# A change to a kernel

A Trainium2 kernel in raw Bass. Each change is traced through the code before it is run; then its result is given, and at the end why.

## The inputs

The reference program's inputs, by name, type and shape:

~~~text
x: float32 [625, 1024]
src: int32 [10000]
dst: int32 [10000]
L0_gnn_W: float32 [1024, 1024]
L0_gnn_b: float32 [1024]
L0_ffn_lin0_w: float32 [1024, 1024]
L0_ffn_lin0_b: float32 [1024]
L0_ffn_swi1_w1: float32 [1024, 1024]
L0_ffn_swi1_b1: float32 [1024]
L0_ffn_swi1_w2: float32 [1024, 1024]
L0_ffn_swi1_b2: float32 [1024]
L0_ffn_gate_w: float32 [8, 1024]
L0_ffn_exp_w1: float32 [8, 1024, 1024]
L0_ffn_exp_w3: float32 [8, 1024, 1024]
L0_ffn_exp_w2: float32 [8, 1024, 1024]
L0_ffn_sh_w1: float32 [1024, 2048]
L0_ffn_sh_w3: float32 [1024, 2048]
L0_ffn_sh_w2: float32 [2048, 1024]
L0_ffn_lin1_w: float32 [1024, 1024]
L0_ffn_lin1_b: float32 [1024]
L0_ffn_swi2_w1: float32 [1024, 1024]
L0_ffn_swi2_b1: float32 [1024]
L0_ffn_swi2_w2: float32 [1024, 1024]
L0_ffn_swi2_b2: float32 [1024]
~~~

## The kernel

This version passes the check below. Parts that the changes do not touch are left out, as marked.

~~~python
import concourse.bass as bass
from concourse import mybir
from contextlib import ExitStack
T = 625
D = 1024
EDGES = 10000
EXPERTS = 8
TOP = 4
P = 128
KC = D // P
TT = 125
NT = T // TT
HT = 314
TP = 2 * HT
EC = EDGES // TT
GROUPS = (32, 32, 16)
CAP = 344
SLOT_TILES = [(0, P), (P, P), (2 * P, CAP - 2 * P)]
RING = 4
OV_SLOTS = P
OV_ROUNDS = -(-(T - CAP) // OV_SLOTS)
OV_ALL = OV_ROUNDS * OV_SLOTS
UNITS_UP = 2 * KC
UNITS_EXPERT = 3 * KC
U_GNN = 0
U_LIN0 = U_GNN + KC
U_SWI1 = U_LIN0 + KC
U_SHA = U_SWI1 + UNITS_UP
U_EXP = U_SHA + UNITS_EXPERT
U_SHB = U_EXP + EXPERTS * UNITS_EXPERT
U_LIN1 = U_SHB + UNITS_EXPERT
U_SWI2 = U_LIN1 + KC
UNITS = U_SWI2 + UNITS_UP
B_LIN0, B_S1A, B_S1B, B_LIN1, B_S2A, B_S2B = range(6)
def build(nc, x, src, dst, gnn_b, biases, gate, stream, out):
    f32 = mybir.dt.float32
    f32r = mybir.dt.float32r
    f16 = mybir.dt.float16
    bf16 = mybir.dt.bfloat16
    i32 = mybir.dt.int32
    u32 = mybir.dt.uint32
    ALU = mybir.AluOpType
    ACT = mybir.ActivationFunctionType
    AX = mybir.AxisListType
    h_rows_dram = nc.dram_tensor("h_rows_dram", (T, D), f32).ap()
    y_dram = nc.dram_tensor("y_dram", (EXPERTS * CAP, D), f32).ap()
    ov_dram = nc.dram_tensor("ov_dram", (EXPERTS * OV_ALL, D), f32).ap()
    x1_dram = nc.dram_tensor("x1_dram", (T, D), f32).ap()
    ctx = ExitStack()
    with ctx:
        def sb(name, shape, dt):
            return ctx.enter_context(nc.sbuf_tensor(name, shape, dt))
        def sem(name):
            return ctx.enter_context(nc.semaphore(name))
# ... lines 55 to 59 left out
        yrow = sb("yrow", [P, 3, D], f32)
        raw = sb("raw", [P, RING, D], f32)
        w_hi = sb("w_hi", [P, RING, D], f32r)
        w_lo = sb("w_lo", [P, RING, D], f32r)
        silu = sb("silu", [P, TP], f32)
        prod = sb("prod", [P, 2, TP], f32)
        ident = sb("ident", [P, P], f32)
        bias = sb("bias", [P, 6, KC], f32)
        stats = sb("stats", [P, NT, KC, 6], f32)
        sums = sb("sums", [P, 3, NT], f32)
        mv = sb("mv", [P, NT, 2], f32)
        rstd = sb("rstd", [P, NT], f32)
        dis = sb("dis", [P, NT], f32)
        brow = sb("brow", [P, NT], f32)
        ones = sb("ones", [P, 2], f32)
        lg = sb("lg", [P, NT, EXPERTS], f32)
        score = sb("score", [P, NT, EXPERTS], f32)
        rank = sb("rank", [P, NT, EXPERTS], f32)
        mask = sb("mask", [P, NT, EXPERTS], f32)
        mask16 = sb("mask16", [P, NT, EXPERTS], f16)
        slot = sb("slot", [P, NT, EXPERTS], f32)
        ykey = sb("ykey", [P, NT, EXPERTS], f32)
        pick = sb("pick", [P, NT, EXPERTS], f32)
        col1 = sb("col1", [P, NT], f32)
        top_row = sb("top_row", [P, TOP, NT], f32)
        top_idx = sb("top_idx", [P, TOP, NT], u32)
        top_w = sb("top_w", [P, TOP, NT], f32)
        used = sb("used", [P, EXPERTS], f32)
        most = sb("most", [P, 1], f32)
        most_i = sb("most_i", [P, 1], i32)
        ov_idx = sb("ov_idx", [P, TOP, NT], u32)
        ov_w = sb("ov_w", [P, TOP, NT], f32)
        tok_id = sb("tok_id", [P, NT], f16)
        slot_tok = sb("slot_tok", [P, EXPERTS * 3], u32)
        now_tok = sb("now_tok", [P, 3], u32)
        acc = ctx.enter_context(nc.psum_tensor("acc", [P, 8, 512], f32))
        TPB = 4
        def hl(t, n, w):
            return [t[:, s, 0:n * w].rearrange("p (k w) -> p k w", w=w) for s in range(2)]
        a_hi, a_lo = hl(act_a, KC, TP)
        b_hi, b_lo = hl(act_b, KC, TP)
        e_hi, e_lo = hl(act_x, KC, CAP)
        g_hi, g_lo = hl(act_b, KC, CAP)
        xs_hi, xs_lo = hl(act_a, NT, D)
        c_hi, c_lo = hl(act_x, NT, TP)
        counts = gath[:, 0:NT * TP].rearrange("p (i w) -> p i w", w=TP)
        grow = gath[:, 0:3 * D].rearrange("p (s d) -> p s d", d=D)
        gate_raw = gath[:, 0:D]
        gate_hi = act_x[:, 0, 0:D]
        gate_lo = act_x[:, 1, 0:D]
        logits_t = gath[0:EXPERTS, D:D + TP]
        yr = yrow[:, :, :].rearrange("p s d -> p (s d)")
        scratch16 = yr.bitcast(bf16)
        OHR = 4
        oh_dst = scratch16[:, 0:OHR * 626].rearrange("p (s w) -> p s w", w=626)
        oh_src = scratch16[:, OHR * 626:OHR * 626 + OHR * HT].rearrange("p (s w) -> p s w", w=HT)
        onehot = yr.bitcast(f16)[:, 0:2 * NT * CAP].rearrange("p (e i c) -> p e i c", e=2, i=NT)
        iota = yr.bitcast(f16)[:, 3776:3776 + TP]
        tri = yr.bitcast(f16)[:, 4416:4416 + TT]
        full16 = yr.bitcast(f16)[:, 4544:4544 + P]
        lower = yr[:, 2336:2336 + 64].rearrange("p (e j) -> p e j", j=EXPERTS)
        cmp_gt = yr[:, 2400:2400 + 320].rearrange("p (i e j) -> p i e j", i=NT, e=EXPERTS)
        cmp_eq = yr[:, 2720:2720 + 320].rearrange("p (i e j) -> p i e j", i=NT, e=EXPERTS)
        pw = prod[:, :, :].rearrange("p s w -> p (s w)")
        dst_f = pw[:, 0:EC]
        src_f = pw[:, EC:2 * EC]
        src_m = pw[:, 2 * EC:3 * EC]
        src_v = pw[:, 3 * EC:4 * EC]
        idx_i = pw[:, 4 * EC:6 * EC].bitcast(i32)
        upper_i = silu[:, 0:HT].bitcast(i32)
        lower_c = silu[:, HT:2 * HT]
        zeros = pw[:, 800:800 + HT // 2].bitcast(bf16)
        gnn_bb = yr[:, 0:D]
        def acc_dense(s):
            return acc[:, 2 * s:2 * s + 2, 0:HT]
        def halves(t):
            return t.rearrange("p (h n) -> p h n", h=2)
        def back_slot(k):
            return grow[0:TT, k, :] if k < 3 else yrow[0:TT, 0, :]
        def sum_slot(i):
            return yrow[0:TT, 1 + i % 2, :]
        def count_bank(g, i):
            return (NT * g + i) % 8
        def ysum(m):
            return rows[:, :, :].rearrange("p i d -> p (i d)")[:, m * TP:(m + 1) * TP]
        raw_loaded = [sem(f"raw_loaded{s}") for s in range(RING)]
        hi_split = sem("hi_split")
        lo_split = sem("lo_split")
        unit_done = sem("unit_done")
        const_ready = sem("const_ready")
        ident_zero = sem("ident_zero")
        tri_set = sem("tri_set")
        idx_loaded = sem("idx_loaded")
        x_loaded = sem("x_loaded")
        small_loaded = sem("small_loaded")
        onehot_ready = sem("onehot_ready")
        onehot_used = sem("onehot_used")
        counts_done = sem("counts_done")
        counts_read = sem("counts_read")
        banks_read = sem("banks_read")
        gnn_b_loaded = sem("gnn_b_loaded")
# ... lines 161 to 190 left out
        dve_chain = sem("dve_chain")
        chain = [dve_chain, 0]
        out_saved = sem("out_saved")
        class Stage:
            def __init__(self, name, base):
                self.base = base
                self.silu = sem(name + "_silu")
                self.prod = sem(name + "_prod")
                self.hi = sem(name + "_hi")
                self.lo = sem(name + "_lo")
# ... lines 201 to 223 left out
        routed = sem("routed")
# ... lines 225 to 249 left out
        OVS = RING - 1
# ... lines 251 to 277 left out
        def fullest(eng):
            eng.wait_ge(routed, 1)
            return eng.value_load(most_i[0:1, 0:1], min_val=0, max_val=T)
        block = ctx.enter_context(nc.Block())
        @block.sync
        def _(sp):
            sp.dma_start(idx_i[0:TT, 0:EC], dst).then_inc(idx_loaded, 16)
            sp.dma_start(idx_i[0:TT, EC:2 * EC], src).then_inc(idx_loaded, 16)
            sp.dma_start(rows[0:TT, :, :], x.rearrange("(i p) d -> p i d", p=TT)).then_inc(x_loaded, 16)
            for s in range(RING):
# ... lines 288 to 296 left out
        def arrived(eng, u, off):
            s = off % RING
            if isinstance(u, int):
                eng.wait_ge(raw_loaded[s], 16 * ((u + off) // RING + 1))
                if u + off >= RING:
                    eng.wait_ge(unit_done, u + off - RING + 1)
            else:
                eng.wait_ge(raw_loaded[s], u * (16 // RING) + 16 * (off // RING + 1))
                eng.wait_ge(unit_done, u + (off - RING + 1))
            return s
        def split_hi(u, off):
            s = arrived(nc.scalar, u, off)
            nc.scalar.activation(w_hi[:, s, :], raw[:, s, :], ACT.Copy).then_inc(hi_split, 1)
        def split_lo(u, off):
            s = arrived(nc.gpsimd, u, off)
            if isinstance(u, int):
                nc.gpsimd.wait_ge(hi_split, u + off + 1)
            else:
                nc.gpsimd.wait_ge(hi_split, u + (off + 1))
            nc.gpsimd.tensor_tensor(w_lo[:, s, :], raw[:, s, :], w_hi[:, s, :].bitcast(f32),
                                    ALU.subtract).then_inc(lo_split, 1)
        @block.gpsimd
        def _(pool):
            pool.iota(iota[:, :], [[1, TP]], base=0, channel_multiplier=0,
                      allow_small_or_imprecise_dtypes=True).then_inc(const_ready, 1)
            pool.iota(tok_id[:, :], [[TT, NT]], base=0, channel_multiplier=1,
                      allow_small_or_imprecise_dtypes=True).then_inc(const_ready, 1)
            pool.memset(zeros[:, :], 0.0).then_inc(const_ready, 1)
            pool.memset(ones[:, :], 1.0).then_inc(const_ready, 1)
            pool.memset(ident[:, :], 0.0).then_inc(ident_zero, 1)
            pool.wait_ge(ident_zero, 1)
            pool.affine_select(out=ident[:, :], in_=ident[:, :], compare_op=ALU.not_equal, fill=1.0, base=0,
# ... lines 329 to 335 left out
            pool.memset(tri[0:TT, :], 1.0).then_inc(tri_set, 1)
            pool.memset(full16[:, :], 1.0).then_inc(tri_set, 1)
            pool.memset(lower[:, :, :], 1.0).then_inc(tri_set, 1)
            pool.wait_ge(tri_set, 3)
# ... lines 340 to 346 left out
            def gather(e):
                pool.tensor_copy(now_tok[:, :], slot_tok[:, bass.ds(3 * e, 3)]).then_inc(now_ready, 1)
                pool.wait_ge(h_saved, 16)
                pool.wait_ge(now_ready, e + 1)
                pool.sem_inc(gather_go, 1)
                for n, (c0, cn) in enumerate(SLOT_TILES):
                    pool.indirect_dma_start(out=grow[0:cn, n, :], out_offset=None, in_=h_rows_dram,
                                            in_offset=bass.IndirectOffsetOnAxis(ap=now_tok[0:cn, n:n + 1], axis=0)
                                            ).then_inc(gathered, 16)
            for j in range(UNITS_EXPERT):
                if j == 12:
                    pool.wait_ge(routed, 1)
                    pool.wait_ge(tok_copied, 1)
                    pool.wait_ge(ln_tp, 2 * NT)
# ... lines 361 to 363 left out
            def save_y(e):
                pool.wait_ge(y_copied, e * KC + KC)
                pool.sem_inc(save_go, 1)
                for n, (c0, cn) in enumerate(SLOT_TILES):
                    pool.dma_start(y_dram[bass.ds(e * CAP + c0, cn), :],
                                   yrow[0:cn, n, :]).then_inc(y_saved, 16)
# ... lines 370 to 383 left out
            with pool.If(fullest(pool) > CAP):
                pool.wait_ge(y_saved, 16 * 3 * EXPERTS)
                pool.wait_ge(xe_tp, EXPERTS * KC)
                pool.iota(ov_iota, [[1, OV_ALL]], base=CAP, channel_multiplier=0,
                          allow_small_or_imprecise_dtypes=True).then_inc(ov_ready, 1)
                with pool.Fori(0, OV_ROUNDS) as c:
                    with pool.Fori(0, EXPERTS) as e:
# ... lines 391 to 428 left out
        def _(act):
# ... lines 430 to 447 left out
            for i in range(NT):
                act.wait_ge(counts_read, i + 1)
                act.activation(c_hi[0:TT, i, :], counts[0:TT, i, :], ACT.Copy).then_inc(counts_hi, 1)
            act.dma_start(gnn_bb[0:TT, :], gnn_b.partition_broadcast(TT)).then_inc(gnn_b_loaded, 16)
            act.wait_ge(deg_done, 1)
# ... lines 453 to 481 left out
            def linear_hi(st, o_hi, b):
                for m in range(KC):
                    split_hi(st.base, m + 3)
                    act.wait_ge(unit_done, st.base + m + 1)
                    act.activation(halves(o_hi[:, m, :]), acc_dense(m % 2), ACT.Identity,
                                   bias=bias[:, b, m:m + 1]).then_inc(st.hi, 1)
            def gated_pair(st, m, o_hi, b, last=False):
                if st.base + 2 * m + 3 < UNITS:
                    split_hi(st.base, 2 * m + 3)
                act.wait_ge(unit_done, st.base + 2 * m + 1)
                if m >= 1:
                    act.wait_ge(st.prod, m)
                kw = {} if b is None else {"bias": bias[:, b, m:m + 1]}
                act.activation(halves(silu[:, :]), acc_dense(0), ACT.Silu, **kw).then_inc(st.silu, 1)
                if st.base + 2 * m + 4 < UNITS:
                    split_hi(st.base, 2 * m + 4)
# ... lines 498 to 512 left out
            def expert_in_hi(e, m):
                act.wait_ge(xe_tp, e * KC + (m + 1))
                act.activation(e_hi[:, m, :], acc[:, TPB + 2 + m % 2, 0:CAP], ACT.Copy).then_inc(xe_hi, 1)
            for m in range(KC):
                split_hi(U_SHA + UNITS_UP, m + 3)
                act.wait_ge(unit_done, U_SHA + UNITS_UP + m + 1)
                if m == 0:
                    act.wait_ge(h_saved, 16)
                act.activation(halves(ysum(m)), acc_dense(m % 2), ACT.Copy).then_inc(sha_y, 1)
                expert_in_hi(0, m)
            def expert(e, nxt):
                base = e * UNITS_EXPERT + U_EXP
                for m in range(KC):
                    split_hi(base, 2 * m + 3)
                    act.wait_ge(unit_done, base + (2 * m + 1))
                    if m >= 1:
                        act.wait_ge(exp.prod, e * KC + m)
                    act.activation(silu[:, 0:CAP], acc[:, 2 * m % 4, 0:CAP], ACT.Silu).then_inc(exp.silu, 1)
                    split_hi(base, 2 * m + 4)
                    act.wait_ge(exp.prod, e * KC + (m + 1))
                    act.activation(g_hi[:, m, :], prod[:, m % 2, 0:CAP], ACT.Copy).then_inc(exp.hi, 1)
                for m in range(KC):
                    split_hi(base, UNITS_UP + m + 3)
                    act.wait_ge(unit_done, base + (UNITS_UP + m + 1))
                    if m >= 2:
                        act.wait_ge(y_tp, e * KC + (m - 1))
                    act.activation(prod[:, m % 2, 0:CAP], acc[:, m % 4, 0:CAP], ACT.Copy).then_inc(yt_copied, 1)
                    if nxt:
                        expert_in_hi(e + 1, m)
# ... lines 542 to 544 left out
            with act.If(fullest(act) > CAP):
                act.wait_ge(y_tp, EXPERTS * KC)
                with act.Fori(0, OV_ROUNDS) as c:
                    with act.Fori(0, EXPERTS) as e:
                        n = c * EXPERTS + e
                        def load_unit(j, count):
                            act.dma_start(ov_raw, stream[bass.ds(e * UNITS_EXPERT + U_EXP + j, 1), :, :]
                                          .rearrange("u p n -> (u p) n")).then_inc(ov_loaded, 16)
                            act.wait_ge(ov_loaded, count * 16 + 16)
                            act.activation(w_hi[:, OVS, :], ov_raw, ACT.Copy).then_inc(ov_hi, 1)
                            act.wait_ge(ov_unit, count + 1)
# ... lines 556 to 560 left out
                        with act.Fori(0, KC) as m:
                            load_unit(m * 2, n * UNITS_EXPERT + m * 2)
                            load_unit(m * 2 + 1, n * UNITS_EXPERT + m * 2 + 1)
                            act.activation(silu[:, 0:OV_SLOTS], acc[:, 0, 0:OV_SLOTS], ACT.Silu).then_inc(ov_silu, 1)
                            act.wait_ge(ov_prod, n * KC + m + 1)
                            act.activation(g_hi[:, bass.ds(m, 1), 0:OV_SLOTS].rearrange("p m t -> p (m t)"),
# ... lines 567 to 592 left out
        def _(dve):
            def link(ins):
                chain[1] += 1
                ins.then_inc(chain[0], 1)
                dve.wait_ge(chain[0], chain[1])
            dve.wait_ge(idx_loaded, 32)
            dve.tensor_copy(dst_f[0:TT, :], idx_i[0:TT, 0:EC])
            link(dve.tensor_copy(src_f[0:TT, :], idx_i[0:TT, EC:2 * EC]))
            link(dve.tensor_scalar(src_v[0:TT, :], src_f[0:TT, :], float(HT), None, ALU.is_ge))
            link(dve.scalar_tensor_tensor(out=src_m[0:TT, :], in0=src_v[0:TT, :], scalar=-float(HT),
                                          in1=src_f[0:TT, :], op0=ALU.mult, op1=ALU.add))
            link(dve.tensor_scalar(src_v[0:TT, :], src_v[0:TT, :], 4095.0, 1.0, ALU.mult, ALU.add))
            dve.wait_ge(const_ready, 6)
            def onehots(j, s):
                dve.tensor_scalar(oh_dst[0:TT, s, 0:T], iota[0:TT, 0:T], dst_f[0:TT, j], None, ALU.is_equal)
                dve.tensor_scalar(oh_src[0:TT, s, :], iota[0:TT, 0:HT], src_m[0:TT, j], src_v[0:TT, j],
                                  ALU.is_equal, ALU.mult).then_inc(onehot_ready, 1)
            def iteration(it):
                for s in range(OHR):
                    if isinstance(it, int):
                        if it >= 1:
                            dve.wait_ge(onehot_used, it * OHR + s + 1 - OHR)
                        onehots(slice(it * OHR + s, it * OHR + s + 1), s)
                    else:
                        dve.wait_ge(onehot_used, it * OHR + (s + 1 - OHR))
                        onehots(bass.ds(it * OHR + s, 1), s)
            def decode(g, i):
                if i == 0:
                    dve.wait_ge(counts_done, g + 1)
                v = acc[0:TT, count_bank(g, i), 0:HT]
                low, high = counts[0:TT, i, 0:HT], counts[0:TT, i, HT:TP]
                link(dve.tensor_scalar(upper_i[0:TT, :], v, 1.0 / 4096, -0.5 + 2.0 ** -13, ALU.mult, ALU.add))
                if g == 0:
                    dve.scalar_tensor_tensor(out=low, in0=upper_i[0:TT, :], scalar=-4096.0, in1=v,
                                             op0=ALU.mult, op1=ALU.add).then_inc(banks_read, 1)
                    link(dve.tensor_copy(high, upper_i[0:TT, :]))
                else:
                    dve.scalar_tensor_tensor(out=lower_c[0:TT, :], in0=upper_i[0:TT, :], scalar=-4096.0,
                                             in1=v, op0=ALU.mult, op1=ALU.add).then_inc(banks_read, 1)
                    dve.wait_ge(banks_read, NT * g + i + 1)
                    dve.tensor_tensor(low, low, lower_c[0:TT, :], ALU.add)
                    link(dve.tensor_tensor(high, high, upper_i[0:TT, :], ALU.add))
                if g == len(GROUPS) - 1:
                    own = counts[0:TT, i, i * TT:(i + 1) * TT]
                    dve.tensor_tensor(own, own, ident[0:TT, 0:TT], ALU.add).then_inc(counts_read, 1)
            iteration(0)
            with dve.Fori(1, GROUPS[0] // OHR) as it:
                iteration(it)
            at = GROUPS[0] // OHR
            for g in range(1, len(GROUPS)):
                iteration(at)
                decode(g - 1, 0)
                decode(g - 1, 1)
                for i in range(2, NT):
                    iteration(at + i - 1)
                    decode(g - 1, i)
                done, at = at + NT - 1, at + GROUPS[g] // OHR
                if g == 1:
                    dve.wait_ge(squares_ready, 1)
                    dve.tensor_scalar(mv[0:TT, :, 1], sums[0:TT, 1, :], 1.0 / D, 1e-5, ALU.mult,
                                      ALU.add).then_inc(var_ready, 1)
                if done < at:
                    with dve.Fori(done, at) as it:
                        iteration(it)
                if g == 1:
                    dve.wait_ge(root_ready, 1)
                    link(dve.reciprocal(rstd[0:TT, :], rstd[0:TT, :]))
                    dve.tensor_tensor(sums[0:TT, 2, :], sums[0:TT, 0, :], rstd[0:TT, :],
                                      ALU.mult).then_inc(shift_ready, 1)
            for i in range(NT):
                decode(len(GROUPS) - 1, i)
            for i in range(NT):
                dve.wait_ge(counts_hi, i + 1)
                dve.tensor_tensor(c_lo[0:TT, i, :], counts[0:TT, i, :], c_hi[0:TT, i, :].bitcast(f32),
                                  ALU.subtract).then_inc(counts_lo, 1)
            dve.wait_ge(deg_root, 1)
# ... lines 669 to 693 left out
            def tp_tokens(pair, i):
                b = TPB + 2 * pair + (i == 4)
                return acc[0:TT, b, (i % 4) * P:(i % 4) * P + P]
            last_stat = [None]
            def block_stats(m):
                dve.wait_ge(gnn_x1, m + 1)
                for i in range(NT):
                    last_stat[0] = dve.bn_stats(stats[0:TT, i, m, :], rows[0:TT, i, m * P:(m + 1) * P])
# ... lines 702 to 714 left out
            link(a)
            dve.tensor_scalar(mv[0:TT, :, 1], mv[0:TT, :, 1], 1e-5, None, ALU.add).then_inc(ln_var, 1)
            dve.wait_ge(ln_root, 1)
            link(dve.reciprocal(rstd[0:TT, :], rstd[0:TT, :]))
            def ln_low(i):
                for q in range(2):
                    dve.wait_ge(ln_hi, 2 * i + q + 1)
                    o = slice(4 * q, 4 * q + 4), slice(i * TT, (i + 1) * TT)
                    dve.tensor_tensor(a_lo[:, o[0], o[1]],
                                      acc[:, TPB + (2 * i + q) % 4, 0:4 * TT].rearrange("p (k t) -> p k t", k=4),
                                      a_hi[:, o[0], o[1]].bitcast(f32), ALU.subtract).then_inc(ln_lo, 1)
            for i in range(NT):
                if i >= 3:
                    dve.wait_ge(ln_tp, 2 * (i - 2))
                dve.tensor_scalar(grow[0:TT, i % 3, :], rows[0:TT, i, :], mv[0:TT, i, 0:1], rstd[0:TT, i:i + 1],
                                  ALU.subtract, ALU.mult).then_inc(ln_rows, 1)
                if i >= 1:
                    ln_low(i - 1)
            ln_low(NT - 1)
            def linear_lo(st, o_hi, o_lo, b):
                for m in range(KC):
                    dve.wait_ge(st.hi, m + 1)
                    dve.scalar_tensor_tensor(out=halves(o_lo[:, m, :]), in0=acc_dense(m % 2),
                                             scalar=bias[:, b, m:m + 1], in1=halves(o_hi[:, m, :].bitcast(f32)),
                                             op0=ALU.add, op1=ALU.subtract).then_inc(st.lo, 1)
            def gated_pair(st, m, o_hi, o_lo, b, tp=None):
                dve.wait_ge(unit_done, st.base + 2 * m + 2)
                dve.wait_ge(st.silu, m + 1)
                if tp is not None and m >= 2:
                    dve.wait_ge(tp, m - 1)
                if b is None:
                    dve.tensor_tensor(halves(prod[:, m % 2, :]), acc_dense(1), halves(silu[:, :]),
                                      ALU.mult).then_inc(st.prod, 1)
                else:
                    dve.scalar_tensor_tensor(out=halves(prod[:, m % 2, :]), in0=acc_dense(1),
                                             scalar=bias[:, b, m:m + 1], in1=halves(silu[:, :]),
                                             op0=ALU.add, op1=ALU.mult).then_inc(st.prod, 1)
                if o_lo is not None:
                    dve.wait_ge(st.hi, m + 1)
# ... lines 754 to 758 left out
            def h_rows(m):
                dve.wait_ge(h_tp, m + 1)
                if m == 0:
                    dve.wait_ge(x1_saved, 16)
                dve.tensor_copy(rows[0:TT, 0:4, m * P:(m + 1) * P],
                                acc[0:TT, TPB + 2 * (m % 2), :].rearrange("p (i d) -> p i d", d=P))
                dve.tensor_copy(rows[0:TT, 4, m * P:(m + 1) * P], tp_tokens(m % 2, 4)).then_inc(h_copied, 1)
# ... lines 766 to 770 left out
            def bc(ap, axis):
                return ap.unsqueeze(axis)
            def route_scores():
# ... lines 774 to 778 left out
                dve.wait_ge(exped, 1)
                link(dve.tensor_reduce(col1[0:TT, :], score[0:TT, :, :], AX.X, ALU.add))
                link(dve.reciprocal(col1[0:TT, :], col1[0:TT, :]))
                link(dve.tensor_tensor(score[0:TT, :, :], score[0:TT, :, :],
                                       col1[0:TT, :].unsqueeze(2).to_broadcast([TT, NT, EXPERTS]), ALU.mult))
                sj = score[0:TT, :, :].unsqueeze(2).to_broadcast([TT, NT, EXPERTS, EXPERTS])
                se = score[0:TT, :, :].unsqueeze(3).to_broadcast([TT, NT, EXPERTS, EXPERTS])
                dve.wait_ge(tri_set, 5)
                dve.tensor_tensor(cmp_gt[0:TT], sj, se, ALU.is_gt)
                link(dve.tensor_tensor(cmp_eq[0:TT], sj, se, ALU.is_equal))
                link(dve.tensor_tensor(cmp_eq[0:TT], cmp_eq[0:TT],
                                       lower[0:TT].unsqueeze(1).to_broadcast([TT, NT, EXPERTS, EXPERTS]), ALU.mult))
                link(dve.tensor_tensor(cmp_gt[0:TT], cmp_gt[0:TT], cmp_eq[0:TT], ALU.add))
                link(dve.tensor_reduce(rank[0:TT, :, :], cmp_gt[0:TT], AX.X, ALU.add))
                dve.tensor_scalar(mask[0:TT, :, :], rank[0:TT, :, :], float(TOP), None, ALU.is_lt)
                dve.tensor_scalar(mask16[0:TT, :, :], rank[0:TT, :, :], float(TOP), None,
                                  ALU.is_lt).then_inc(mask_ready, 1)
            def picks(rows_of, weights_of, to_rows, to_weights):
                for k in range(TOP):
                    for what, to in ((rows_of, to_rows), (weights_of, to_weights)):
                        link(dve.scalar_tensor_tensor(out=pick[0:TT, :, :], in0=rank[0:TT, :, :], scalar=float(k),
                                                      in1=what[0:TT, :, :], op0=ALU.is_equal, op1=ALU.mult))
                        link(dve.tensor_reduce(to[0:TT, k, :], pick[0:TT, :, :], AX.X, ALU.add))
            def route_slots():
                dve.wait_ge(slots_done, 1)
                pos = acc[0:TT, TPB + 1, 0:NT * EXPERTS].rearrange("p (i e) -> p i e", e=EXPERTS)
                tot = acc[0:TT, TPB + 1, NT * EXPERTS:(NT + 1) * EXPERTS]
                link(dve.tensor_reduce(most[0:TT, :], tot, AX.X, ALU.max))
                link(dve.tensor_copy(most_i[0:TT, :], most[0:TT, :]))
                link(dve.scalar_tensor_tensor(out=slot[0:TT, :, :], in0=pos, scalar=1.0, in1=mask[0:TT, :, :],
                                              op0=ALU.add, op1=ALU.mult))
                link(dve.tensor_scalar(slot[0:TT, :, :], slot[0:TT, :, :], -1.0, None, ALU.add))
                link(dve.tensor_tensor(score[0:TT, :, :], score[0:TT, :, :], mask[0:TT, :, :], ALU.mult))
                link(dve.tensor_reduce(col1[0:TT, :], score[0:TT, :, :], AX.X, ALU.add))
                link(dve.reciprocal(col1[0:TT, :], col1[0:TT, :]))
                link(dve.tensor_tensor(score[0:TT, :, :], score[0:TT, :, :],
                                       col1[0:TT, :].unsqueeze(2).to_broadcast([TT, NT, EXPERTS]), ALU.mult))
                link(dve.scalar_tensor_tensor(out=lg[0:TT, :, :], in0=pos, scalar=float(CAP), in1=score[0:TT, :, :],
                                              op0=ALU.is_lt, op1=ALU.mult))
                for e in range(EXPERTS):
                    last = dve.tensor_scalar(ykey[0:TT, :, e], pos[:, :, e], float(CAP - 1), float(e * CAP),
                                             ALU.min, ALU.add)
                link(last)
                picks(ykey, lg, top_row, top_w)
                dve.tensor_copy(top_idx[0:TT, :, :], top_row[0:TT, :, :]).then_inc(routed, 1)
            def slot_onehots(q):
                if q >= 1:
                    dve.wait_ge(tok_done, q)
                for e in range(2):
                    for i in range(NT):
                        last = dve.tensor_scalar(onehot[0:TT, e, i, :], iota[0:TT, 0:CAP],
                                                 slot[0:TT, i, 2 * q + e:2 * q + e + 1], None, ALU.is_equal)
                last.then_inc(oh_ready, 1)
            def token_lists(q):
                dve.wait_ge(tok_done, q + 1)
                for e in range(2):
                    t = acc[:, TPB + 2, 4 * e:4 * e + 3]
                    c = 3 * (2 * q + e)
                    dve.tensor_copy(slot_tok[:, c:c + 2], t[:, 0:2])
                    last = dve.tensor_copy(slot_tok[0:CAP - 2 * P, c + 2:c + 3], t[0:CAP - 2 * P, 2:3])
                last.then_inc(tok_copied, 1)
            for m in range(KC):
                gated_pair(sha, m, b_hi, b_lo, None)
                if m == 0:
                    dve.wait_ge(logits_summed, 1)
                    dve.tensor_copy(halves(logits_t), acc[0:EXPERTS, TPB:TPB + 2, 0:HT]).then_inc(logits_copied, 1)
                if m == 1:
                    route_scores()
# ... lines 847 to 853 left out
            def expert_in_lo(e, m):
                dve.wait_ge(xe_hi, e * KC + (m + 1))
                dve.tensor_tensor(e_lo[:, m, :], acc[:, TPB + 2 + m % 2, 0:CAP], e_hi[:, m, :].bitcast(f32),
                                  ALU.subtract).then_inc(xe_lo, 1)
            for m in range(KC):
                expert_in_lo(0, m)
            def y_rows(e, m):
                dve.wait_ge(y_tp, e * KC + (m + 1))
                b = acc[:, TPB + m % 2, :]
                cn = CAP - 2 * P
                dve.tensor_copy(yrow[:, 0:2, m * P:(m + 1) * P], b[:, 0:2 * P].rearrange("p (s d) -> p s d", d=P))
                dve.tensor_copy(yrow[0:cn, 2, m * P:(m + 1) * P], b[0:cn, 2 * P:3 * P]).then_inc(y_copied, 1)
            def expert(e, nxt, prev=True):
                base = e * UNITS_EXPERT + U_EXP
                for m in range(KC):
                    dve.wait_ge(unit_done, base + (2 * m + 2))
                    dve.wait_ge(exp.silu, e * KC + (m + 1))
                    dve.tensor_tensor(prod[:, m % 2, 0:CAP], acc[:, (2 * m + 1) % 4, 0:CAP], silu[:, 0:CAP],
                                      ALU.mult).then_inc(exp.prod, 1)
                    dve.wait_ge(exp.hi, e * KC + (m + 1))
                    dve.tensor_tensor(g_lo[:, m, :], prod[:, m % 2, 0:CAP], g_hi[:, m, :].bitcast(f32),
                                      ALU.subtract).then_inc(exp.lo, 1)
                if prev:
                    dve.wait_ge(y_saved, e * (16 * 3))
                for m in range(KC):
                    if m >= 1:
                        y_rows(e, m - 1)
                    if nxt:
                        expert_in_lo(e + 1, m)
                y_rows(e, KC - 1)
# ... lines 884 to 887 left out
            def add_back(i):
                for k in range(TOP):
                    dve.wait_ge(back[k], 16 * (i + 1))
                    w = top_w[0:TT, k, i:i + 1]
                    if k == 0:
                        if i >= 2:
                            dve.wait_ge(sum_tp, 2 * (i - 1))
                        dve.tensor_scalar(sum_slot(i), back_slot(k), w, None, ALU.mult).then_inc(back_used, 1)
                    else:
                        dve.wait_ge(back_used, TOP * i + k)
                        dve.scalar_tensor_tensor(out=sum_slot(i), in0=back_slot(k), scalar=w,
                                                 in1=sum_slot(i), op0=ALU.mult,
                                                 op1=ALU.add).then_inc(back_used, 1)
            ys = rows[:, :, :].rearrange("p i d -> p (i d)")[:, 0:KC * TP].rearrange("p (k t) -> p k t", t=TP)
            def add_tile(i):
                for q in range(2):
                    dve.wait_ge(sum_tp, 2 * i + q + 1)
                    add_to_sum(TPB + q, i, q, sum_used)
            def add_to_sum(bank, i, q, done):
                y = ys[:, 4 * q:4 * q + 4, i * TT:(i + 1) * TT]
                return dve.tensor_tensor(y, y, acc[:, bank, 0:4 * TT].rearrange("p (k t) -> p k t", t=TT),
                                         ALU.add).then_inc(done, 1)
            with dve.If(fullest(dve) > CAP):
                main_chain = chain[:]
                chain[:] = [ov_chain, 0]
                dve.wait_ge(ov_ready, 1)
                with dve.Fori(0, OV_ROUNDS) as c:
                    with dve.Fori(0, EXPERTS) as e:
                        n = c * EXPERTS + e
                        def low_part(count):
                            dve.wait_ge(ov_hi, count + 1)
                            dve.tensor_tensor(w_lo[:, OVS, :], ov_raw, w_hi[:, OVS, :].bitcast(f32),
                                              ALU.subtract).then_inc(ov_lo, 1)
# ... lines 921 to 933 left out
                        with dve.Fori(0, KC) as m:
# ... lines 935 to 938 left out
                            dve.tensor_tensor(prod[:, 0, 0:OV_SLOTS], acc[:, 1, 0:OV_SLOTS], silu[:, 0:OV_SLOTS],
                                              ALU.mult).then_inc(ov_prod, 1)
                            dve.wait_ge(ov_ghi, n * KC + m + 1)
                            at = [t[:, bass.ds(m, 1), 0:OV_SLOTS].rearrange("p m t -> p (m t)")
# ... lines 943 to 945 left out
                        with dve.Fori(0, KC) as m:
                            low_part(n * UNITS_EXPERT + m + UNITS_UP)
                            dve.wait_ge(ov_yx, n * KC + m + 1)
                            dve.tensor_copy(ov_out[:, bass.ds(m * P, P)], acc[:, TPB + 3, 0:P]).then_inc(ov_y, 1)
                for e in range(EXPERTS):
                    last = dve.tensor_scalar(ykey[0:TT, :, e], slot[0:TT, :, e], float(-CAP), 0.0, ALU.add, ALU.max)
# ... lines 952 to 959 left out
                for n in range(NT * TOP):
# ... lines 961 to 963 left out
                    if k == 0:
                        dve.tensor_scalar(ov_out[0:TT, :], ov_in[0:TT, :], w, None, ALU.mult).then_inc(ov_used, 1)
                    else:
                        dve.wait_ge(ov_used, n)
                        dve.scalar_tensor_tensor(out=ov_out[0:TT, :], in0=ov_in[0:TT, :], scalar=w,
                                                 in1=ov_out[0:TT, :], op0=ALU.mult, op1=ALU.add).then_inc(ov_used, 1)
                    if k == TOP - 1:
                        for q in range(2):
# ... lines 972 to 981 left out
            for m in range(KC):
                dve.wait_ge(unit_done, U_SHB + UNITS_UP + m + 1)
                if m == 0:
                    dve.wait_ge(sum_used, 2 * NT)
                dve.tensor_tensor(halves(prod[:, m % 2, :]), acc_dense(m % 2), halves(ysum(m)),
                                  ALU.add).then_inc(shb_sum, 1)
                dve.wait_ge(shb_dhi, m + 1)
                dve.tensor_tensor(a_lo[:, m, :], prod[:, m % 2, :], a_hi[:, m, :].bitcast(f32),
                                  ALU.subtract).then_inc(shb_dlo, 1)
            linear_lo(lin1, b_hi, b_lo, B_LIN1)
            def out_rows(m):
                dve.wait_ge(o_tp, m + 1)
                if m == 0:
                    dve.wait_ge(x1_back, 16)
                r = rows[0:TT, 0:4, m * P:(m + 1) * P]
                dve.tensor_tensor(r, acc[0:TT, TPB + 2 * (m % 2), :].rearrange("p (i d) -> p i d", d=P), r, ALU.add)
                r = rows[0:TT, 4, m * P:(m + 1) * P]
                dve.tensor_tensor(r, tp_tokens(m % 2, 4), r, ALU.add).then_inc(o_rows, 1)
            for m in range(KC):
                gated_pair(swi2, m, None, None, B_S2B, o_tp)
# ... lines 1002 to 1005 left out
        def _(pe):
# ... lines 1007 to 1025 left out
            def column_sums(bank, rhs, done):
                for r in range(NT):
                    for i in range(NT):
                        last = pe.matmul(acc[0:TT, bank, r:r + 1], counts[0:TT, i, r * TT:(r + 1) * TT], rhs(i),
                                         start=(i == 0), stop=(i == NT - 1))
                last.then_inc(done, 1)
            pe.wait_ge(counts_read, NT)
            column_sums(0, lambda i: ones[0:TT, 0:1], deg_done)
            pe.wait_ge(dis_ready, 1)
            column_sums(7, lambda i: dis[0:TT, i:i + 1], sums_done)
            def products(outs, hi, lo, x_hi, x_lo, first, last):
                for w, xs_ in ((hi, x_hi), (hi, x_lo), (lo, x_hi)):
                    for h, o in enumerate(outs):
                        ins = pe.matmul(o, w, xs_[h], start=(first and w is hi and xs_ is x_hi),
                                        stop=(last and w is lo))
                return ins
            for m in range(KC):
# ... lines 1043 to 1052 left out
                last.then_inc(z_done, 1)
            def unit(u, off, x_hi, x_lo, banks, width, ready=None):
                s = off % RING
                if isinstance(u, int):
                    pe.wait_ge(hi_split, u + off + 1)
                    pe.wait_ge(lo_split, u + off + 1)
                else:
                    pe.wait_ge(hi_split, u + (off + 1))
                    pe.wait_ge(lo_split, u + (off + 1))
                outs = [acc[:, b, 0:width] for b in banks]
                for k in range(KC):
                    if ready is not None:
                        ready(k)
                    xx = [[t[:, k, h * width:(h + 1) * width] for h in range(len(banks))] for t in (x_hi, x_lo)]
                    last = products(outs, w_hi[:, s, k * P:(k + 1) * P], w_lo[:, s, k * P:(k + 1) * P],
                                    xx[0], xx[1], k == 0, k == KC - 1)
                last.then_inc(unit_done, 1)
            def dense(u, off, x_hi, x_lo, ready=None):
                unit(u, off, x_hi, x_lo, (2 * (off % 2), 2 * (off % 2) + 1), HT, ready)
            def both(hi, lo):
                def ready(k):
                    pe.wait_ge(hi, k + 1)
                    pe.wait_ge(lo, k + 1)
                return ready
            def to_rows(src_t, pair, done):
                for i in range(NT):
                    b = TPB + 2 * pair + (i == 4)
                    last = pe.transpose(acc[0:TT, b, (i % 4) * P:(i % 4) * P + P],
                                        src_t[:, i * TT:(i + 1) * TT], ident[:, :])
                last.then_inc(done, 1)
            def gnn_turn(m):
                pe.wait_ge(gnn_copy, m + 1)
                if m >= 2:
                    pe.wait_ge(gnn_x1, m - 1)
                to_rows(prod[:, m % 2, :], m % 2, gnn_tp)
# ... lines 1088 to 1111 left out
            def linear(st, x_hi, x_lo, first_ready, freed):
                for m in range(KC):
                    if m >= 2:
                        pe.wait_ge(st.lo, m - 1)
                    elif m == 0:
                        freed()
                    dense(st.base, m, x_hi, x_lo, first_ready if m == 0 else None)
            def gated(st, x_hi, x_lo, first_ready, after=None, freed=None):
                for m in range(KC):
                    if m >= 1:
                        pe.wait_ge(st.silu, m)
                    elif freed is not None:
                        freed()
                    dense(st.base, 2 * m, x_hi, x_lo, first_ready if m == 0 else None)
                    if m >= 1:
                        pe.wait_ge(st.prod, m)
                    dense(st.base, 2 * m + 1, x_hi, x_lo)
                    if after is not None:
                        after(m)
# ... lines 1131 to 1134 left out
            def h_turn(m):
                pe.wait_ge(swi1.prod, m + 1)
                if m >= 2:
                    pe.wait_ge(h_copied, m - 1)
                to_rows(prod[:, m % 2, :], m % 2, h_tp)
# ... lines 1140 to 1179 left out
            def expert_in(e, m):
                if isinstance(e, int):
                    if m == 0:
                        pe.wait_ge(gathered, 16 * 3 * (e + 1))
                else:
                    if m == 0:
                        pe.wait_ge(gathered, e * (16 * 3) + 16 * 3)
                if m >= 2:
                    pe.wait_ge(xe_lo, e * KC + (m - 1))
                for n, (c0, cn) in enumerate(SLOT_TILES):
                    last = pe.transpose(acc[:, TPB + 2 + m % 2, c0:c0 + cn], grow[0:cn, n, m * P:(m + 1) * P],
                                        ident[0:cn, 0:cn])
                last.then_inc(xe_tp, 1)
            for m in range(KC):
                if m >= 2:
                    pe.wait_ge(sha_y, m - 1)
                elif m == 0:
                    pe.wait_ge(sha.silu, KC)
                else:
                    pe.wait_ge(sha.prod, KC)
                dense(U_SHA + UNITS_UP, m, b_hi, b_lo, both(sha.hi, sha.lo) if m == 0 else None)
                if m == 0:
                    pe.wait_ge(tok_copied, 4)
                expert_in(0, m)
            def turn_y(e, m):
                pe.wait_ge(yt_copied, e * KC + (m + 1))
                if m >= 2:
                    pe.wait_ge(y_copied, e * KC + (m - 1))
                for n, (c0, cn) in enumerate(SLOT_TILES):
                    last = pe.transpose(acc[0:cn, TPB + m % 2, n * P:(n + 1) * P], prod[:, m % 2, c0:c0 + cn],
                                        ident[:, :])
                last.then_inc(y_tp, 1)
            def expert(e, nxt):
                base = e * UNITS_EXPERT + U_EXP
                def in_ready(k):
                    pe.wait_ge(xe_hi, e * KC + (k + 1))
                    pe.wait_ge(xe_lo, e * KC + (k + 1))
                def hidden_ready(k):
                    pe.wait_ge(exp.hi, e * KC + (k + 1))
                    pe.wait_ge(exp.lo, e * KC + (k + 1))
                for j in range(UNITS_UP):
                    m = j // 2
                    if m >= 2:
                        pe.wait_ge(exp.silu if j % 2 == 0 else exp.prod, e * KC + (m - 1))
                    unit(base, j, e_hi, e_lo, (j % 4,), CAP, in_ready if j == 0 else None)
                for m in range(KC):
                    if m >= 4:
                        pe.wait_ge(yt_copied, e * KC + (m - 3))
                    elif m == 0:
                        pe.wait_ge(exp.silu, e * KC + KC)
                    elif m == 1:
                        pe.wait_ge(exp.prod, e * KC + KC)
                    unit(base, UNITS_UP + m, g_hi, g_lo, (m % 4,), CAP, hidden_ready if m == 0 else None)
                    if m >= 1:
                        turn_y(e, m - 1)
                    if nxt:
                        expert_in(e + 1, m)
                turn_y(e, KC - 1)
            pe.wait_ge(sha_y, KC)
            with pe.Fori(0, EXPERTS - 1) as e:
                expert(e, True)
            expert(EXPERTS - 1, False)
            def shb_extra(m):
                if 2 <= m < NT + 2:
                    i = m - 2
                    pe.wait_ge(back_used, TOP * (i + 1))
                    for q in range(2):
                        if i >= 1:
                            pe.wait_ge(sum_used, 2 * (i - 1) + q + 1)
                        elif q == 0:
                            pe.wait_ge(y_copied, EXPERTS * KC)
                        for k in range(4):
                            last = pe.transpose(acc[:, TPB + q, k * TT:(k + 1) * TT],
                                                sum_slot(i)[:, (4 * q + k) * P:(4 * q + k + 1) * P],
                                                ident[0:TT, 0:TT])
                        last.then_inc(sum_tp, 1)
            with pe.If(fullest(pe) > CAP):
                pe.wait_ge(y_copied, EXPERTS * KC)
                pe.wait_ge(yt_copied, EXPERTS * KC)
                def ov_products(count, bank, x_hi, x_lo):
                    pe.wait_ge(ov_lo, count + 1)
                    for k in range(KC):
                        last = products([acc[:, bank, 0:OV_SLOTS]], w_hi[:, OVS, k * P:(k + 1) * P],
                                        w_lo[:, OVS, k * P:(k + 1) * P], [x_hi[:, k, 0:OV_SLOTS]],
                                        [x_lo[:, k, 0:OV_SLOTS]], k == 0, k == KC - 1)
                    last.then_inc(ov_unit, 1)
                with pe.Fori(0, OV_ROUNDS) as c:
                    with pe.Fori(0, EXPERTS) as e:
                        n = c * EXPERTS + e
                        pe.wait_ge(ov_oh, n + 1)
# ... lines 1270 to 1282 left out
                        with pe.Fori(0, KC) as m:
                            pe.wait_ge(ov_glo, n * KC + KC)
                            ov_products(n * UNITS_EXPERT + m + UNITS_UP, 0, g_hi, g_lo)
                            pe.wait_ge(ov_yt, n * KC + m + 1)
                            pe.transpose(acc[:, TPB + 3, 0:P], prod[:, 1, 0:OV_SLOTS], ident[:, :]).then_inc(ov_yx, 1)
                for i in range(NT):
                    pe.wait_ge(ov_used, TOP * (i + 1))
# ... lines 1290 to 1300 left out
            for m in range(KC):
                if m >= 2:
                    pe.wait_ge(shb_sum, m - 1)
                elif m == 0:
                    pe.wait_ge(shb.silu, KC)
                else:
                    pe.wait_ge(shb.prod, KC)
                dense(U_SHB + UNITS_UP, m, b_hi, b_lo, both(shb.hi, shb.lo) if m == 0 else None)
            linear(lin1, a_hi, a_lo, both(shb_dhi, shb_dlo), lambda: pe.wait_ge(shb_sum, KC - 1))
            def o_turn(m):
                pe.wait_ge(swi2.prod, m + 1)
                if m >= 2:
                    pe.wait_ge(o_rows, m - 1)
                to_rows(prod[:, m % 2, :], m % 2, o_tp)
# ... lines 1315 to 1317 left out
def kernel(**inputs):
# ... lines 1319 to 1321 left out
    def units(w):
        w = np.asarray(w)
        return w.reshape(KC, P, -1, P).transpose(2, 1, 0, 3).reshape(-1, P, D)
    def pairs(a, b):
        return np.stack([units(a), units(b)], axis=1).reshape(-1, P, D)
# ... lines 1327 to 1350 left out
    aps = {n: nc.dram_tensor(n + "_dram", a.shape, mybir.dt.from_np(a.dtype), kind="ExternalInput").ap()
           for n, a in arrays.items()}
    out = nc.dram_tensor("out_dram", (T, D), mybir.dt.float32, kind="ExternalOutput").ap()
# ... lines 1354 to 1357 left out
~~~

## The check

Each version is built for the chip and then run in the instruction-level simulator with its race detector on. The run must end, and the outputs must be finite and agree with the reference within bounds. A version can fail by a data race, a semaphore race, a deadlock, NaN or inf, wrong values, a read of memory that it has not written, or a refusal by the build. The simulator fills memory that was never written with NaN and refuses most reads of bytes that still belong to an earlier tile. The race detector takes semaphore waits and drains, with what follows from them, as order. Queue order serves between TensorE's matmuls and transposes, except in the row-tile case below; on another engine it does not order a compute instruction's write after an earlier compute instruction's read, whatever the distance. It also counts as data races, when nothing orders them, two engines on one PSUM bank and 32-partition quadrant, reads included; two matmuls from different row tiles of one tiling mode into one bank and quadrant; and two Pool instructions in which different Q7 cores both read or both write the same 16 partitions, the cores being counted from each operand's start partition. A wait on an engine's compute instruction covers its earlier compute instructions. Most reads of SBUF or PSUM bytes last written under another tensor's name are refused, padding included.

## Change 1, to the kernel above

~~~diff
--- before.py
+++ after.py
@@ -15,6 +15,7 @@
 EC = EDGES // TT
 GROUPS = (32, 32, 16)
 CAP = 344
+WIDTHS = (CAP - 48, CAP - 32, CAP - 24, CAP - 16, CAP)
 SLOT_TILES = [(0, P), (P, P), (2 * P, CAP - 2 * P)]
 RING = 4
 OV_SLOTS = P
@@ -84,7 +85,7 @@
         top_row = sb("top_row", [P, TOP, NT], f32)
         top_idx = sb("top_idx", [P, TOP, NT], u32)
         top_w = sb("top_w", [P, TOP, NT], f32)
-        used = sb("used", [P, EXPERTS], f32)
+        used_i = sb("used_i", [P, EXPERTS], i32)
         most = sb("most", [P, 1], f32)
         most_i = sb("most_i", [P, 1], i32)
         ov_idx = sb("ov_idx", [P, TOP, NT], u32)
@@ -126,7 +127,7 @@
         src_m = pw[:, 2 * EC:3 * EC]
         src_v = pw[:, 3 * EC:4 * EC]
         idx_i = pw[:, 4 * EC:6 * EC].bitcast(i32)
-        upper_i = silu[:, 0:HT].bitcast(i32)
+        upper_i = silu[:, 0:2 * HT].rearrange("p (h c) -> p h c", h=2).bitcast(i32)
         lower_c = silu[:, HT:2 * HT]
         zeros = pw[:, 800:800 + HT // 2].bitcast(bf16)
         gnn_bb = yr[:, 0:D]
@@ -620,21 +621,25 @@
                 if i == 0:
                     dve.wait_ge(counts_done, g + 1)
                 v = acc[0:TT, count_bank(g, i), 0:HT]
+                upper = upper_i[0:TT, i % 2, :]
                 low, high = counts[0:TT, i, 0:HT], counts[0:TT, i, HT:TP]
-                link(dve.tensor_scalar(upper_i[0:TT, :], v, 1.0 / 4096, -0.5 + 2.0 ** -13, ALU.mult, ALU.add))
+                link(dve.tensor_scalar(upper, v, 1.0 / 4096, -0.5 + 2.0 ** -13, ALU.mult, ALU.add))
                 if g == 0:
-                    dve.scalar_tensor_tensor(out=low, in0=upper_i[0:TT, :], scalar=-4096.0, in1=v,
+                    dve.scalar_tensor_tensor(out=low, in0=upper, scalar=-4096.0, in1=v,
                                              op0=ALU.mult, op1=ALU.add).then_inc(banks_read, 1)
-                    link(dve.tensor_copy(high, upper_i[0:TT, :]))
+                    link(dve.tensor_copy(high, upper))
+                    own = counts[0:TT, i, i * TT:(i + 1) * TT]
+                    link(dve.tensor_tensor(own, own, ident[0:TT, 0:TT], ALU.add))
                 else:
-                    dve.scalar_tensor_tensor(out=lower_c[0:TT, :], in0=upper_i[0:TT, :], scalar=-4096.0,
+                    dve.scalar_tensor_tensor(out=lower_c[0:TT, :], in0=upper, scalar=-4096.0,
                                              in1=v, op0=ALU.mult, op1=ALU.add).then_inc(banks_read, 1)
                     dve.wait_ge(banks_read, NT * g + i + 1)
                     dve.tensor_tensor(low, low, lower_c[0:TT, :], ALU.add)
-                    link(dve.tensor_tensor(high, high, upper_i[0:TT, :], ALU.add))
-                if g == len(GROUPS) - 1:
-                    own = counts[0:TT, i, i * TT:(i + 1) * TT]
-                    dve.tensor_tensor(own, own, ident[0:TT, 0:TT], ALU.add).then_inc(counts_read, 1)
+                    last = dve.tensor_tensor(high, high, upper, ALU.add)
+                    if g == len(GROUPS) - 1:
+                        last.then_inc(counts_read, 1)
+                    else:
+                        link(last)
             iteration(0)
             with dve.Fori(1, GROUPS[0] // OHR) as it:
                 iteration(it)
@@ -805,6 +810,7 @@
                 tot = acc[0:TT, TPB + 1, NT * EXPERTS:(NT + 1) * EXPERTS]
                 link(dve.tensor_reduce(most[0:TT, :], tot, AX.X, ALU.max))
                 link(dve.tensor_copy(most_i[0:TT, :], most[0:TT, :]))
+                dve.tensor_copy(used_i[0:TT, :], tot)
                 link(dve.scalar_tensor_tensor(out=slot[0:TT, :, :], in0=pos, scalar=1.0, in1=mask[0:TT, :, :],
                                               op0=ALU.add, op1=ALU.mult))
                 link(dve.tensor_scalar(slot[0:TT, :, :], slot[0:TT, :, :], -1.0, None, ALU.add))
@@ -1209,7 +1215,7 @@
                     last = pe.transpose(acc[0:cn, TPB + m % 2, n * P:(n + 1) * P], prod[:, m % 2, c0:c0 + cn],
                                         ident[:, :])
                 last.then_inc(y_tp, 1)
-            def expert(e, nxt):
+            def expert(e, nxt, width):
                 base = e * UNITS_EXPERT + U_EXP
                 def in_ready(k):
                     pe.wait_ge(xe_hi, e * KC + (k + 1))
@@ -1221,7 +1227,7 @@
                     m = j // 2
                     if m >= 2:
                         pe.wait_ge(exp.silu if j % 2 == 0 else exp.prod, e * KC + (m - 1))
-                    unit(base, j, e_hi, e_lo, (j % 4,), CAP, in_ready if j == 0 else None)
+                    unit(base, j, e_hi, e_lo, (j % 4,), width, in_ready if j == 0 else None)
                 for m in range(KC):
                     if m >= 4:
                         pe.wait_ge(yt_copied, e * KC + (m - 3))
@@ -1229,16 +1235,30 @@
                         pe.wait_ge(exp.silu, e * KC + KC)
                     elif m == 1:
                         pe.wait_ge(exp.prod, e * KC + KC)
-                    unit(base, UNITS_UP + m, g_hi, g_lo, (m % 4,), CAP, hidden_ready if m == 0 else None)
+                    unit(base, UNITS_UP + m, g_hi, g_lo, (m % 4,), width, hidden_ready if m == 0 else None)
                     if m >= 1:
                         turn_y(e, m - 1)
                     if nxt:
                         expert_in(e + 1, m)
                 turn_y(e, KC - 1)
+            def expert_of(e, nxt):
+                tokens = pe.value_load(used_i[0:1, bass.ds(e, 1)], min_val=0, max_val=T)
+                def choose(widths):
+                    if len(widths) == 1:
+                        expert(e, nxt, widths[0])
+                    else:
+                        with pe.If(tokens <= widths[0]):
+                            expert(e, nxt, widths[0])
+                        with pe.Else():
+                            choose(widths[1:])
+                choose(WIDTHS)
             pe.wait_ge(sha_y, KC)
+            for b in range(4):
+                pe.matmul(acc[:, b, 0:CAP], full16[0:TT, :], onehot[0:TT, 0, 0, :], start=True, stop=True)
+            pe.wait_ge(routed, 1)
             with pe.Fori(0, EXPERTS - 1) as e:
-                expert(e, True)
-            expert(EXPERTS - 1, False)
+                expert_of(e, True)
+            expert_of(EXPERTS - 1, False)
             def shb_extra(m):
                 if 2 <= m < NT + 2:
                     i = m - 2
~~~

### Trace

1. The hunks, in order.
- `WIDTHS` is added: 296, 312, 320, 328, 344.
- `used` [P, 8] f32 becomes `used_i` [P, 8] i32, the same size.
- `upper_i` becomes a view [P, 2, 314] over `silu[:, 0:628]`. `lower_c` stays `silu[:, HT:2 * HT]`.
- `decode` takes `upper = upper_i[0:TT, i % 2, :]`. The `own` add moves from g = 2 to g = 0. In g = 2 the `high` add carries the `counts_read` increment and no `link`.
- `route_slots` copies `tot` (PSUM bank TPB+1) into `used_i`.
- The PE `expert` gets `width` for its matmul columns in banks 0 to 3. `expert_of` loads a count and picks a branch.
- Four extra matmuls go into banks 0 to 3, followed by `pe.wait_ge(routed, 1)`.

2. `WIDTHS`: the last entry is CAP, so the fallback branch is the old width. A chosen width is at least the token count whenever the count is at most 344. Above 344 the full 344 columns are computed and the overflow path handles the rest. Every width fits the 512 fp32 columns of a bank.

3. Where do the two halves of `upper_i` lie? `"p (h c) -> p h c"` with h=2 gives c = 314. Half 0 is columns 0..313 of `silu` and half 1 is columns 314..627. `lower_c` is columns 314..627. So for odd i, `upper` and `lower_c` are the same 314 words. Which groups use both has to be traced.

4. Group g = 0. At i = 0, `upper` is half 0, written and linked. The `scalar_tensor_tensor` reads it into `low`, and `link(dve.tensor_copy(high, upper))` follows. At i = 1, `upper` is half 1, and `lower_c` is not used in this group, so nothing is lost. The new `own` add reads what the preceding link has made complete, on both the `low` and `high` parts. It writes after those writers. For i = 2, `own` spans columns 250..374, crossing 314, and both parts are covered. `ident` is read after `dve.wait_ge(const_ready, 6)`, as in the former place, though some of the constant increments are left out. The identity is added once per tile and later groups only add to it. The moved add closes.

5. Group g = 1, i = 1. `link(dve.tensor_scalar(upper, ...))` fills columns 314..627 with the int32 upper count. Then `out=lower_c[0:TT, :], in0=upper` overwrites those columns, in place, with the fp32 lower count. `dve.wait_ge(banks_read, 7)` waits for that (NT * 1 + 1 + 1 = 7). `low` gets the right value. Then `last = dve.tensor_tensor(high, high, upper, ALU.add)` reads the same words as int32. A lower count of 1.0 has the bits 0x3F800000, which is 1065353216 as an integer. `high` for this tile therefore takes a huge number wherever the lower count is nonzero. This is ordered, hence no race, but the number is wrong. i = 3 repeats it. `link(last)` closes the tile in this group.

6. Group g = 2, where the link is gone. The DVE order from i = 0 to i = 1 is:
- `link(tensor_scalar)` writes half 0.
- The `scalar_tensor_tensor` writes `lower_c` and increments `banks_read`.
- `dve.wait_ge(banks_read, 11)`.
- `dve.tensor_tensor(low, low, lower_c[0:TT, :], ALU.add)` reads columns 314..627.
- `last` reads half 0 and increments `counts_read`.
- In decode(2, 1), `tensor_scalar` writes half 1, columns 314..627.

Is there a wait between the `low` add and that write? The branch `if g == len(GROUPS) - 1: last.then_inc(counts_read, 1)` issues no DVE wait. `if i == 0: dve.wait_ge(counts_done, g + 1)` does not run for i = 1. The last wait was banks_read 11, whose increment comes from an instruction before the read. The wait inside the `link` of the i = 1 write comes after that write. So a read of `silu` 314..627 is followed by a write of the same bytes on DVE with nothing ordering them. By the check's own statement, queue order on this engine does not order a write after an earlier read. The code issues the pair on every run, and i = 2 to i = 3 repeats it.

7. Was it ordered before? The old `link(dve.tensor_tensor(high, ...))` waited for an instruction after the `low` add, and so covered it. Both the removed link and the moved `upper` half are needed for the fault. For the remaining tiles, half 0 read at i = 0 and rewritten at i = 2 is separated by the link in decode(2, 1), which covers earlier instructions. `lower_c` read at i = 1 and rewritten by the `scalar_tensor_tensor` at i = 2 is separated by the link of i = 2.

8. Readers of `counts`: ACT waits `counts_read` i + 1 and PE waits NT. The increment is on the `high` add, and a wait on it covers the earlier `low` add, so both halves of each tile are complete for them. There are five increments in total, as before. This handover holds.

9. `used_i`: DVE reads `tot` from PSUM after `slots_done` and writes int32 to SBUF on rows 0..124, as is done for `most_i`. PE loads row 0 after `pe.wait_ge(routed, 1)`. `routed` is incremented by a later DVE instruction, which covers the copy. The links after the copy keep later DVE work behind it too.

10. The four matmuls: `pe.wait_ge(sha_y, KC)` stands ahead of them, and ACT's last reads of banks 0 to 3 carry `sha_y`. DVE's reads from the shared-expert products were covered by `sha.prod` KC. The operands are f16 views of `yrow`. `full16` begins at f16 column 4544, and `onehot` 0..343 holds finite 0/1 values written before the `tok_copied` 4 wait. DVE rewrites `yrow` in `y_rows` only after a `y_tp`, which PE issues afterwards. Contraction is over 125 rows and the output is 344 columns, with start set. Thus columns beyond a narrow width hold finite data that ACT and DVE read through 0:CAP. Those columns become slots past the token count, which no token selects.

11. Branches: each PE branch issues the same waits and increments, only the width differs, and exactly one branch runs. Counts for `unit_done`, `y_tp` and `xe_tp` stay equal to the old ones. Whether a left-out line still names `used` cannot be seen, and no verdict rests on it.

12. Weighing: two faults share one cause, the odd half of `upper_i` lying on `lower_c`. The overwritten upper count (step 5) would give wrong numbers, visible only when outputs are compared. The unordered rewrite of `lower_c` in group 2 (step 6) is issued on every schedule and is met by the race detector during the run. The forecast is a data race on `silu` columns 314..627, with wrong values behind it.

Verdict before the run: it fails with a data race (chance of passing: 3 in 100).

### Result

The version failed with a data race.

~~~text
RaceCondition: Single-core race (core 0)
WRITE(silu) without proper synchronization with prior op READ(silu) which is DVE instruction #211, but this WRITE is only synchronized with DVE instructions through #210.
Prior Instruction I-2813 : DVE TensorTensor wait:S[banks_read]>=11 out=[dt.float32@gath_set:[[3140, 125], [1, 314]]] in=[dt.float32@gath_set:[[3140, 125], [1, 314]], dt.float32@silu_set+314:[[628, 125], [1, 314]]] op=AluOpType.add 
Current Instruction I-2815 : DVE TensorScalarPtr out=[dt.int32@silu_set+314:[[628, 125], [1, 314]]] in=[dt.float32@acc_set+1536:[[4096, 125], [1, 314]], 0.000244140625, -0.4998779296875] op0=AluOpType.mult reverse0=False op1=AluOpType.add reverse1=False apply_transpose=False is_tensor_scalar_addr=False is_scalar_tensor_tensor=False is_tensor_tensor_scan=False negate_second_output=False  update:S[dve_chain]++1
~~~

## Trying a fix

Step 6 found this fault, and step 5 its companion. Instruction #211, I-2813, is the `low` add reading `silu_set+314` after banks_read 11; I-2815 is decode(2, 1) rewriting those words, covered only through #210. `lower_c` needs words outside both halves of `upper_i`.

~~~diff
--- before.py
+++ after.py
@@ -129,5 +129,5 @@
         idx_i = pw[:, 4 * EC:6 * EC].bitcast(i32)
         upper_i = silu[:, 0:2 * HT].rearrange("p (h c) -> p h c", h=2).bitcast(i32)
-        lower_c = silu[:, HT:2 * HT]
+        lower_c = pw[:, 6 * EC:6 * EC + HT]
         zeros = pw[:, 800:800 + HT // 2].bitcast(bf16)
         gnn_bb = yr[:, 0:D]
~~~

`lower_c` moves to `prod` columns 480..793, after `idx_i` ends and before `zeros` begins at 800, so both halves of `upper_i` stand alone. Its reuse by the next tile is separated by the link on that tile's `upper` write, and each half returns two tiles later behind such a link. The risks are a left-out line using those `prod` columns during decoding, and a later fault in the width branches; neither shows in the printed code. Chance of passing: 88 in 100.

The patched version passed the check.

The run confirms that moving `lower_c` off the odd half of `upper_i` cures the race, and the outputs agree; the patched version was not run on a chip. No wait was added and the dropped link stays dropped. The price is `prod` columns 480..793 during decoding; the odd half could move there instead. "each half returns two tiles later" fails between groups: i = 4 and the next i = 0 share half 0, with the links that end the earlier group's i = 4 between them (that of the `own` add in g = 0, `link(last)` in g = 1).

## Why change 1 failed

The rule comes from the check: on DVE, queue order does not order a write after an earlier read. In the original kernel `link(dve.tensor_tensor(high, high, ...))` covered the read of `lower_c`, and `upper_i` did not overlap it.

Whether a chip is harmed by this write after a read alone is not settled here. The overlap itself harms by the code's arithmetic: for odd i in g = 1 and 2, `high` adds fp32 lower counts read as int32 (no output was compared in the run).

The trace in hindsight. The forecast was right. Step 6 decided it, and step 7 correctly named the lost link. Step 5's wrong values were not seen, as the race stopped the version first; the patched version lacks that fault too, since `lower_c` no longer shares words with the odd `upper`. Its passing run also agrees with steps 8 to 11 in the simulator, and it settles step 11's doubt: no left-out line that was built still needs `used`.

To carry over. When a view of a scratch buffer is moved or split, compute its columns against every other view of that tensor, even where no wait is dropped. On an engine other than TensorE, also look for a wait or a drain that orders each read before the next write of those bytes.
